# A change to a kernel

A Trainium2 kernel in raw Bass. Each change is traced through the code before it is run; then its result is given, and at the end why.

## The kernel

This version passes the check below. Parts that the changes do not touch are left out, as marked.

~~~python
from contextlib import ExitStack
import concourse.bass as bass
from concourse import mybir
F32 = mybir.dt.float32
F16 = mybir.dt.float16
BF16 = mybir.dt.bfloat16
I32 = mybir.dt.int32
ALU = mybir.AluOpType
ACT = mybir.ActivationFunctionType
X = mybir.AxisListType.X
P = 128
B, T, D = 4, 512, 512
E, F = 8, 2048
S = B * T
C = 640
MT = T // P
NT = S // P
KD = D // P
NF = F // P
NS = C // P
WIDE = 512
FULL = WIDE // P
REST = C - WIDE
PART = 32
PARTS = REST // PART
# ... lines 26 to 40 left out
SKIP = 4096.0
def need(eng, sem, value):
    if not isinstance(value, int) or value > 0:
        eng.wait_ge(sem, value)
def alone(eng, sem):
    eng.sem_inc(sem, 1)
class Chain:
    def __init__(self, eng, sem, base, steps):
        self.eng, self.sem, self.base, self.steps, self.n = eng, sem, base, steps, 0
    def step(self, ins):
        ins.then_inc(self.sem, 1)
        self.n += 1
# ... lines 53 to 59 stand in the diff
        def ps(name, shape, dt):
            return stack.enter_context(nc.psum_tensor(name, shape, dt))
        def sem(name):
            return stack.enter_context(nc.semaphore(name))
        x_t = x.rearrange("b (m p) d -> p (b m) d", p=P)
        ctx_t = ctx_in.rearrange("b (k p) n -> b p k n", p=P)
        out_t = out.rearrange("b (m p) d -> b p m d", p=P)
        out_rows = out.rearrange("b t d -> (b t) d")
# ... lines 68 to 73 stand in the diff
        w1_split = sb("w1_split", [P, 2, KD, F], F16)
        KB = 256
        region = sb("region", [P, 102 * KB], F32)
        def cut(start_kib, kib, dt=F32):
            piece = region[:, start_kib * KB:(start_kib + kib) * KB]
            return piece if dt == F32 else piece.bitcast(dt)
        w2_split = cut(0, 32, F16).rearrange("p (h f d) -> p h f d", h=2, f=NF)
        hidden = cut(32, 32, F16).rearrange("p (h f c) -> p h f c", h=2, f=NF)
        hidden_rest = cut(64, 8, F16).rearrange("p (h f r c) -> p h f r c", h=2, r=PARTS, f=NF)
        rest_rows = cut(64, 8, F16).rearrange("p (h n) -> p h n", h=2)[:, :, 0:NF * PART]
        xT = cut(72, 10, F16).rearrange("p (j c) -> p j c", j=2 * KD)
        x_slots = cut(82, 10, F16).rearrange("p (s c) -> p s c", s=NS)
        acc = cut(92, 10).rearrange("p (s d) -> p s d", s=NS)
# ... lines 87 to 91 left out
        xn_split = cut(80, 8, F16).rearrange("p (m h d) -> p m h d", m=MT, h=2)
        xnT = cut(88, 8).rearrange("p (m k t) -> p m k t", m=MT, k=KD)
        logits, prob, chosen, pos = (
            cut(96, 2)[:, j * NT * E:(j + 1) * NT * E].rearrange("p (i e) -> p i e", i=NT) for j in range(4))
# ... lines 96 to 104 left out
        warm = small[:, 7 * P:7 * P + 2]
# ... lines 106 to 115 left out
        ident16 = sb("ident16", [P, P], F16)
        before = sb("before", [P, P], F16)
        ones16 = sb("ones16", [P, P], F16)
        lower_e = sb("lower_e", [P, E, E], F32)
        slot_iota = sb("slot_iota", [P, C], F16)
        wg_sb = sb("wg_sb", [P, KD, E], F32)
        gains = sb("gains", [P, 2], F32)
        tanhs = sb("tanhs", [P, 2], F32)
# ... lines 124 to 128 left out
        std2 = sb("std2", [P, MT], F32)
        rstd = sb("rstd", [P, MT], F32)
        bn2 = sb("bn2", [P, 2, MT, 6], F32)
        mv2 = sb("mv2", [P, NT, 2], F32)
        shift = sb("shift", [P, NT], F32)
        var_eps2 = sb("var_eps2", [P, NT], F32)
        std_b = sb("std_b", [P, NT], F32)
        std2_b = sb("std2_b", [P, NT], F32)
        rstd_b = sb("rstd_b", [P, NT], F32)
        squares = sb("squares", [P, 2, KD], F32)
        norms = sb("norms", [P, 2], F32)
# ... lines 140 to 150 stand in the diff
        back_next = sb("back_next", [P, NS], I32)
        back_now = sb("back_now", [P, NS], I32)
        gate_next = sb("gate_next", [P, NS], F32)
        gate_now = sb("gate_now", [P, NS], F32)
        gate_rest = sb("gate_rest", [P, 2], F32)
        is_small = sb("is_small", [P, E], F32)
        top1 = sb("top1", [P, NF], F32)
        top2 = sb("top2", [P, KD], F32)
        peak = sb("peak", [P, 2], F32)
        peak_all = sb("peak_all", [P, 2], F32)
        unit = sb("unit", [P, 2], F32)
        w_scale = sb("w_scale", [P, 2], F32)
        w_unscale = sb("w_unscale", [P, 2], F32)
        above = cut(40, 4).rearrange("p (i e f) -> p i e f", i=NT, e=E)
        equal = cut(44, 4).rearrange("p (i e f) -> p i e f", i=NT, e=E)
# ... lines 166 to 168 left out
        xT_ps = ps("xT_ps", [P, 2 * KD, P], F16)
# ... lines 170 to 175 left out
        rest_idle = mm1[0][:, 0, 0:E]
# ... lines 177 to 179 left out
        rest_columns = cut(64, 8, F16).rearrange("p (h n) -> p h n", h=2)
        w2_rows = cut(0, 32, F16).rearrange("p (h n) -> p h n", h=2)
# ... lines 182 to 193 left out
        xT_banks = [xT_ps, mm2[0][:, :].bitcast(F16).rearrange("p (j t) -> p j t", j=2 * KD)]
        spare_ps = xT_ps[:, :, :].rearrange("p j t -> p (j t)").bitcast(F32)
        logit_ps = spare_ps[:, 0:NT * E].rearrange("p (i e) -> p i e", i=NT)
        tops_ps = spare_ps[0:JC, NT * E:NT * E + P]
        spread_ps = spare_ps[:, NT * E + P:NT * E + P + JC]
        place_ps = mm1[0][:, 0, 0:(NT + 1) * E].rearrange("p (i e) -> p i e", i=NT + 1)
        sums_ps = (mm1[1][:, 0, 0:KD], marks_ps[:, 0:KD])
        late_logit_ps = mm1[0][:, 1, 0:NT * E].rearrange("p (i e) -> p i e", i=NT)
        def first_onehot(i):
            if i < FIRST_KEPT:
                return cut(32, 8, F16)[:, i * C:(i + 1) * C]
            return cut(48, 16, F16)[:, (i - FIRST_KEPT) * C:(i - FIRST_KEPT + 1) * C]
        found_ps = marks_ps[:, 0:NS * 3].rearrange("p (s c) -> p s c", s=NS)
        names = """consts_in w1_in0 w1_in1 w1_in2 w1_in3 w2_in0 w2_in1
        w2_in2 w2_in3 rows_out split_out const_base consts tanh_ready prep
        var1 std1_ready centred x_up_ready x_mag_ready x_rounded xT_turned xqT_ready
# ... lines 210 to 216 stand in the diff
        q = {n: sem(n) for n in names}
        x_in = [sem(f"x_in{b}") for b in range(B)]
        ctx_in_sem = [sem(f"ctx_in{b}") for b in range(B)]
        w1_in = [q[f"w1_in{k}"] for k in range(KD)]
        w2_in = [q[f"w2_in{k}"] for k in range(KD)]
        x_upped = [sem(f"x_upped{b}") for b in range(B)]
        xq_ready = [sem(f"xq_ready{b}") for b in range(B)]
        c_upped = [sem(f"c_upped{b}") for b in range(B)]
        c_ready = [sem(f"c_ready{b}") for b in range(B)]
        split_ready = [sem(f"split_ready{b}") for b in range(B)]
        x_got = [sem(f"x_got{s}") for s in range(NS)]
# ... lines 228 to 234 stand in the diff
        def _(sp):
            for b in range(B):
                sp.dma_start(x_all[:, b * MT:(b + 1) * MT, :], x_t[:, b * MT:(b + 1) * MT, :]).then_inc(x_in[b], 16)
                sp.dma_start(ctx[b].rearrange("p (k n) -> p k n", k=KD), ctx_t[b]).then_inc(ctx_in_sem[b], 16)
            def load_w1(e, after):
                for k in range(KD):
                    if after is not None:
                        sp.wait_ge(q["w1_lo"], after + k + 1)
                    sp.dma_start(w1_stage[:, k, :], w1_t[e, :, k, :]).then_inc(w1_in[k], 16)
            def load_w2(e, after):
                for k in range(KD):
                    if after is not None:
# ... lines 247 to 264 left out
            def turn_slots(n):
                sp.wait_ge(q["mm1_done"], n * NF)
                alone(sp, q["sp_passed"])
                for s in range(NS):
# ... lines 269 to 275 left out
                    sp.dma_start_transpose(xT[:, :, s * P:(s + 1) * P], x_slots[:, s, :]).then_inc(xT_in[s], 16)
            sp.wait_ge(x_got[FULL], 16)
            sp.dma_start_transpose(xT[:, :, FULL * P:NS * P], x_slots[:, FULL, :]).then_inc(xT_in[FULL], 16)
            with nc.sync.Fori(0, E - 1) as e:
                load_w1(e + 1, e * KD)
                load_w2(e + 1, e * NF)
                turn_slots(e + 1)
        @block.gpsimd
        def _(pool):
            pool.dma_start(wg_sb[:, :, :], wg_t).then_inc(q["consts_in"], 16)
# ... lines 286 to 295 stand in the diff
            nc.gpsimd.affine_select(out=before[:, :], in_=before[:, :], compare_op=ALU.is_ge, fill=1.0, base=0,
                                    pattern=[[-1, P]], channel_multiplier=1)
            nc.gpsimd.affine_select(out=lower_e[:, :, :], in_=lower_e[:, :, :], compare_op=ALU.is_ge, fill=1.0,
# ... lines 299 to 305 stand in the diff
                return nc.gpsimd.tensor_tensor(parts, parts, scales.unsqueeze(2).broadcast_to([P, JC, P]), ALU.mult)
            def context_up(b):
                pool.wait_ge(q["c_up_ready"], b + 1)
                by_blocks(b, c_up[:, b, :]).then_inc(c_upped[b], 1)
            def context_down(b):
                pool.wait_ge(q["c_rounded"], b + 1)
                by_blocks(b, c_deq[:, b, :]).then_inc(c_ready[b], 1)
            def rows_by_blocks(b, scales):
                parts = xq[b % 2].rearrange("p (j n) -> p j n", n=P)
                return nc.gpsimd.tensor_tensor(parts, parts, scales.unsqueeze(2).broadcast_to([P, MT * KD, P]), ALU.mult)
# ... lines 316 to 321 left out
            def low_rows(b):
                pool.wait_ge(q["xn_hi"], 2 * b + 2)
                nc.gpsimd.tensor_tensor(xn_split[:, :, 1, :], xn[:, :, :], xn_split[:, :, 0, :],
                                        ALU.subtract).then_inc(split_ready[b], 2)
            nc.gpsimd.tensor_tensor(warm[:, 0:1], warm[:, 1:2], warm[:, 1:2], ALU.mult)
# ... lines 327 to 336 left out
            def weight_peak(j, n):
                pool.wait_ge(q[f"peak{j + 1}_in"], n)
                alone(pool, q["pool_passed"])
                nc.gpsimd.partition_all_reduce(peak_all[:, j:j + 1], peak[:, j:j + 1], P,
                                               bass.bass_isa.ReduceOp.max).then_inc(q[f"peak{j + 1}_out"], 1)
            def gather_x(n, first=False):
                pool.wait_ge(q["idx_ready"], n + 1)
                if not first:
                    for s in range(NS):
                        pool.wait_ge(xT_in[s], 16 * n)
                alone(pool, q["pool_passed"])
                for s in range(NS):
                    pool.indirect_dma_start(
                        x_slots[:, s, :], None, xsplit,
                        bass.IndirectOffsetOnAxis(ap=row_next[:, s:s + 1], axis=0)).then_inc(x_got[s], 16)
            def gather_acc():
                for s in range(NS):
                    pool.indirect_dma_start(
                        acc[:, s, :], None, out_rows,
                        bass.IndirectOffsetOnAxis(ap=row_next[:, s:s + 1], axis=0)).then_inc(acc_got[s], 16)
            def scatter(e, s):
                pool.wait_ge(q["combined"], e * NS + ORDER.index(s) + 2)
                alone(pool, q["pool_passed"])
                pool.indirect_dma_start(
                    out_rows, bass.IndirectOffsetOnAxis(ap=back_now[:, s:s + 1], axis=0), acc[:, s, :], None,
                    bounds_check=S - 1, oob_is_err=False).then_inc(rows_back[s], 16)
            pool.wait_ge(q["split_out"], 32 * B)
            gather_x(0, first=True)
# ... lines 365 to 371 stand in the diff
                weight_peak(1, e + 1)
                for s in ORDER[1:]:
                    scatter(e, s)
                for s in range(NS):
                    pool.wait_ge(rows_back[s], 16 * e + 16)
                    alone(pool, q["pool_passed"])
                gather_acc()
            for s in ORDER:
                scatter(E - 1, s)
            for s in range(NS):
                pool.wait_ge(rows_back[s], 16 * E)
        @block.tensor
        def _(pe):
# ... lines 385 to 393 left out
            def turn_x(b, ms=range(MT)):
                for m in ms:
# ... lines 396 to 398 left out
                    for k in range(KD):
                        mm = pe.transpose(turn_xs[m % 2][:, k, :], xq[b % 2][:, (m * KD + k) * P:(m * KD + k + 1) * P],
                                          ident32[:, :])
                    mm.then_inc(q["xT_turned"], 1)
            def attend(b, ms=range(MT)):
                for m in ms:
# ... lines 405 to 408 left out
                    for k in range(KD):
                        mm = pe.matmul(prod[i % len(prod)], xqT_of(b)[:, m, k, :], ctx[b][:, k * T:(k + 1) * T],
                                       start=(k == 0), stop=(k == KD - 1))
                    mm.then_inc(q["prod_done"], 1)
            def turn_norm(b, ms=range(MT)):
                for m in ms:
# ... lines 415 to 419 left out
                    for k in range(KD):
                        mm = pe.transpose(turn_ns[m % 2][:, k, :], xn[:, m, k * P:(k + 1) * P], ident32[:, :])
                    mm.then_inc(q["xnT_turned"], 1)
            def router(b, ms=range(MT)):
                for m in ms:
# ... lines 425 to 434 left out
                    for k in range(KD):
                        mm = pe.matmul(logits_of(g)[:, i, :], xnT[:, m, k, :], wg_sb[:, k, :],
                                       start=(k == 0), stop=(k == KD - 1))
                    mm.then_inc(q["logits_done"], 1)
# ... lines 439 to 441 left out
            def place(g):
                pe.wait_ge(q["chosen_ready"], g + 1)
                if g == 0:
                    pe.wait_ge(q["xqT_ready"], NT)
                else:
                    pe.wait_ge(q["place_read"], g)
                for j in range(*GROUPS[g]):
                    pe.matmul(place_ps[:, j, :], before[:, :], chosen16[:, j, :], start=(j == 0), stop=False,
                              skip_group_check=True)
                    mm = pe.matmul(place_ps[:, j + 1:NT + 1, :], ones16[:, :],
# ... lines 452 to 472 stand in the diff
                pe.wait_ge(q["first_list"], 1)
# ... lines 474 to 480 stand in the diff
                pe.wait_ge(x_got[s], 16)
                if s >= 2:
                    pe.wait_ge(xT_in[s - 2], 16)
                for j in range(2 * KD):
                    mm = pe.transpose(into[:, j, :], x_slots[:, s, j * P:(j + 1) * P], ident16[:, :])
                mm.then_inc(q["turned_slots"], 1)
            def keep_busy(n):
                pe.wait_ge(q["sums_read"], 2)
                pe.wait_ge(q["prod_read"], B * MT)
                for _ in range(n):
                    pe.matmul(mm2[1][:, :], ident16[:, :], slot_iota[:, 0:WIDE], start=True, stop=True)
# ... lines 492 to 578 left out
            def first_rest(c):
                with nc.tensor.Fori(0, NF) as f:
                    for k in range(KD):
                        for wh, xh in PASSES:
                            pe.matmul(rest1_flat[:, bass.ds(f * PART, PART)], w1_split[:, wh, k, bass.ds(f * P, P)],
                                      xT[:, xh * KD + k, bass.ds(c * PART + WIDE, PART)],
                                      start=(k == 0 and wh + xh == 0), stop=(k == KD - 1 and wh == 1))
            def second_rest(f, first):
                for hh, wh in PASSES:
                    pe.matmul(rest2, rest_columns[:, hh, bass.ds(f * P, P)], w2_rows[:, wh, bass.ds(f * D, D)],
                              start=(first and hh + wh == 0), stop=(hh == 1), skip_group_check=True)
            def first_rows():
                wide = F // PARTS
                for k in range(KD):
                    for wh, xh in PASSES:
                        for g in range(PARTS):
                            mm = pe.matmul(rest1_flat[PART * g:PART * (g + 1), :], xT[:, xh * KD + k, WIDE:WIDE + PART],
                                           w1_split[:, wh, k, wide * g:wide * (g + 1)],
                                           start=(k == 0 and wh + xh == 0), stop=(k == KD - 1 and wh == 1))
                return mm
            def turn_rows():
                for hh in range(2):
                    for j in range(NF // PARTS):
                        mm = pe.transpose(rest_turns[:, hh, j, :], rest_rows[:, hh, P * j:P * (j + 1)], ident16[:, :])
                return mm
            def second(e, s, last, first=0, end=NF, extra=None):
                if first == 0:
                    pe.wait_ge(q["combined"], e * NS + (1 if s < 2 else ORDER.index(s - 2) + 2))
                for f in range(first, end):
# ... lines 608 to 610 left out
                    for hh, wh in PASSES:
                        mm = pe.matmul(mm2[s % 2][:, :], hidden[:, hh, f, s * P:(s + 1) * P], w2_split[:, wh, f, :],
                                       start=(f == 0 and hh + wh == 0), stop=(f == NF - 1 and hh == 1))
                if end == NF:
                    mm.then_inc(q["mm2_done"], 1)
            def bump(name):
                pe.matmul(rest2[:, 0:E], ident16[:, :], ones16[:, 0:E], start=True, stop=True).then_inc(q[name], 1)
            def end_loop(name):
                pe.matmul(rest_idle, ident16[:, :], ones16[:, 0:E], start=True, stop=True).then_inc(q[name], 1)
# ... lines 620 to 633 left out
            def small_rest(e, last):
# ... lines 635 to 639 left out
                for j in range(NF // PARTS):
                    for hh, wh in PASSES:
                        for g in range(PARTS):
                            f = g * (NF // PARTS) + j
                            mm = pe.matmul(rest2[PART * g:PART * (g + 1), :], hidden_rest[:, hh, f, 0, :],
                                           w2_split[:, wh, f, :], start=(j == 0 and hh + wh == 0),
                                           stop=(j == NF // PARTS - 1 and hh == 1))
                mm.then_inc(q["rest2_done"], 1)
            def large_rest(e, last):
                with nc.tensor.Fori(1, PARTS) as c:
                    pe.wait_ge(q["rest_lo"], e * PARTS + c + 1)
                    alone(pe, q["pe_passed"])
# ... lines 652 to 657 left out
                with nc.tensor.Fori(1, NF) as f:
                    second_rest(f, False)
                end_loop("rest2_done")
            def expert(e, last):
                pe.wait_ge(q["w1_lo"], e * KD + KD)
                for s in range(FULL):
                    pe.wait_ge(xT_in[s], 16 * e + 16)
                for f in range(NF):
                    pe.wait_ge(q["hidden_done"], e * NF + f + 1)
                    for k in range(KD):
                        for wh, xh in PASSES:
# ... lines 669 to 676 stand in the diff
                pe.wait_ge(xT_in[FULL], 16 * e + 16)
                with pe.If(load <= WIDE):
                    no_rest(e, last)
                with pe.Else():
                    some_rest(e, last)
                    with pe.If(load <= WIDE + PART):
                        small_rest(e, last)
                    with pe.Else():
                        large_rest(e, last)
                second(e, 2, last)
                second(e, 3, last)
            pe.wait_ge(q["loads_ready"], 1)
            with nc.tensor.Fori(0, E - 1) as e:
                expert(e, False)
            expert(E - 1, True)
        @block.scalar
        def _(act):
# ... lines 694 to 755 left out
            def gain():
                act.wait_ge(q["consts_in"], 48)
                nc.scalar.activation(tanhs[:, :], gains[:, :], ACT.Tanh).then_inc(q["tanh_ready"], 1)
# ... lines 759 to 788 left out
            def exponents():
                act.wait_ge(q["exp_in"], 1)
                nc.scalar.activation(prob[:, :, :], prob[:, :, :], ACT.Exp).then_inc(q["exp_out"], 1)
# ... lines 792 to 945 left out
            with nc.scalar.Fori(0, E - 1) as e:
                expert(e, False)
            expert(E - 1, True)
        @block.vector
        def _(dve):
# ... lines 951 to 953 left out
            dve.sem_inc(q["found_read"], 1)
# ... lines 955 to 958 left out
            def over(ap, n):
                return ap.unsqueeze(len(ap.shape)).broadcast_to(list(ap.shape) + [n])
            def blocks(ap):
                return ap.rearrange("p (j d) -> p j d", d=P)
            def refine(ch, var, start, work, result):
                ch.step(V.reciprocal(work, start))
                ch.step(V.tensor_tensor(work, var, work, ALU.mult))
                ch.step(V.tensor_tensor(work, start, work, ALU.add))
                ch.step(V.reciprocal(work, work))
                ch.step(V.tensor_scalar(result, work, 2.0, None, ALU.mult))
            prep = Chain(dve, q["prep"], 0, None)
            def row_stats(b):
# ... lines 971 to 973 left out
                prep.step(last)
                for m in range(MT):
                    last = V.bn_aggr(mv[:, m, :], bn[:, m, :])
                prep.step(last)
                need(dve, q["centred"], b - 1)
                V.tensor_scalar(neg_mean[:, b % 2, :], mv[:, :, 0], -1.0, None, ALU.mult)
                V.tensor_scalar(var_eps[:, b % 2, :], mv[:, :, 1], EPS, None, ALU.add).then_inc(q["var1"], 1)
            def row_root(b):
                dve.wait_ge(q["std1_ready"], b + 1)
                refine(prep, var_eps[:, b % 2, :], std[:, b % 2, :], std2[:, :], rstd[:, :])
            def row_scales(b):
                dve.wait_ge(q["centred"], b + 1)
                by_row = over(rstd[:, :], KD)
                top = x_top.rearrange("p (m k) -> p m k", m=MT)
                prep.step(V.tensor_reduce(x_top, blocks(xq[b % 2]), X, ALU.max, apply_absolute_value=True))
                prep.step(V.tensor_tensor(top, top, by_row, ALU.mult))
                prep.step(V.tensor_scalar(x_safe, x_top, ACT_EPS, None, ALU.max))
                V.tensor_scalar(x_deq[:, b, :], x_safe, -1.0 / FP8_MAX, None, ALU.mult)
                prep.step(V.reciprocal(x_top, x_safe))
                V.scalar_tensor_tensor(x_up[:, b, :].rearrange("p (m k) -> p m k", m=MT), top, FP8_MAX, by_row,
                                       ALU.mult, ALU.mult).then_inc(q["x_up_ready"], 1)
            def context_top(b):
                dve.wait_ge(ctx_in_sem[b], 16)
                need(dve, q["ctop_turned"], b)
                V.tensor_reduce(c_top, blocks(ctx[b]), X, ALU.max, apply_absolute_value=True).then_inc(q["ctop"], 1)
            def context_most(b):
# ... lines 1000 to 1002 left out
                prep.step(V.tensor_reduce(c_most, tops_ps, X, ALU.max))
                V.tensor_scalar(c_most_diag, ident32[0:JC, 0:JC], c_most[:, 0:1], None, ALU.mult).then_inc(q["ctop_diag"], 1)
            def context_scales(b):
# ... lines 1006 to 1008 left out
                prep.step(V.reciprocal(c_up[:, b, :], c_all))
                V.tensor_scalar(c_deq[:, b, :], c_all, -1.0 / FP8_MAX, None, ALU.mult)
                V.tensor_scalar(c_up[:, b, :], c_up[:, b, :], FP8_MAX, None, ALU.mult).then_inc(q["c_up_ready"], 1)
            def context_up(b):
                dve.wait_ge(q["c_up_ready"], b + 1)
                V.tensor_tensor(blocks(ctx[b]), blocks(ctx[b]), over(c_up[:, b, :], P), ALU.mult).then_inc(c_upped[b], 1)
            def context_down(b):
                dve.wait_ge(q["c_rounded"], b + 1)
                V.tensor_tensor(blocks(ctx[b]), blocks(ctx[b]), over(c_deq[:, b, :], P), ALU.mult).then_inc(c_ready[b], 1)
            def snap_to(data, mag):
                prep.step(V.scalar_tensor_tensor(data, mag, SNAP_MIN, data, ALU.max, ALU.add))
            def snap_back(data, mag):
                return V.scalar_tensor_tensor(data, mag, SNAP_MIN, data, ALU.max, ALU.subtract)
# ... lines 1022 to 1030 left out
            def residual(b, ms=range(MT)):
                for m in ms:
# ... lines 1033 to 1035 left out
                    V.scalar_tensor_tensor(x_tile(b, m), prod[(b * MT + m) % len(prod)], tanhs[:, 0:1], x_tile(b, m),
                                           ALU.mult, ALU.add).then_inc(q["prod_read"], 1)
# ... lines 1038 to 1040 left out
                prep.step(last)
            def norm_var(g):
# ... lines 1043 to 1045 left out
                prep.step(last)
                V.tensor_scalar(var_eps2[:, i0:i1], mv2[:, i0:i1, 1], EPS, None, ALU.add).then_inc(q["var2"], 1)
            def norm_scale(g):
                tiles = slice(*NORMS[g])
                dve.wait_ge(q["std2_ready"], g + 1)
                refine(prep, var_eps2[:, tiles], std_b[:, tiles], std2_b[:, tiles], rstd_b[:, tiles])
                V.scalar_tensor_tensor(shift[:, tiles], mv2[:, tiles, 0], -1.0, rstd_b[:, tiles], ALU.mult,
                                       ALU.mult).then_inc(q["norm_scale"], 1)
            def low_rows(b, h):
                half = slice(2 * h, 2 * h + 2)
                dve.wait_ge(q["xn_hi"], 2 * b + h + 1)
                V.tensor_tensor(xn_split[:, half, 1, :], xn[:, half, :], xn_split[:, half, 0, :],
                                ALU.subtract).then_inc(split_ready[b], 1)
            def first_norm(j):
                dve.wait_ge(q["summed"], j + 1)
                V.tensor_reduce(norms[:, j:j + 1], sums_ps[j], X, ALU.add).then_inc(q["sums_read"], 1)
                dve.wait_ge(q["sums_read"], j + 1)
                alone(dve, q["norm_in"])
            def first_scale(j):
                dve.wait_ge(q["norm_out"], j + 1)
                u = unit[:, j:j + 1]
                prep.step(V.tensor_scalar(u, norms[:, j:j + 1], W_LEAST, None, ALU.max))
                prep.step(V.tensor_scalar(u.bitcast(I32), u.bitcast(I32), EXPONENT, None, ALU.bitwise_and))
                V.tensor_scalar(w_unscale[:, j:j + 1], u, 1.0 / NORM_TOP, None, ALU.mult)
                prep.step(V.reciprocal(w_scale[:, j:j + 1], u))
# ... lines 1071 to 1073 left out
            def w_peak(n, j):
                parts = (top1, top2)[j]
                V.tensor_reduce(peak[:, j:j + 1], parts[:, :], X, ALU.max).then_inc(q[f"peak{j + 1}_in"], 1)
            def w_scales(n, j, steps):
                ch = Chain(dve, q["scaling"], steps, SCALE_STEPS)
                dve.wait_ge(q[f"peak{j + 1}_out"], n)
                u = unit[:, j:j + 1]
                ch.step(V.tensor_scalar(u, peak_all[:, j:j + 1], W_LEAST, None, ALU.max))
                ch.step(V.tensor_scalar(u.bitcast(I32), u.bitcast(I32), EXPONENT, None, ALU.bitwise_and))
                V.tensor_scalar(w_unscale[:, j:j + 1], u, 1.0 / W_TOP, None, ALU.mult)
                ch.step(V.reciprocal(w_scale[:, j:j + 1], u))
                V.tensor_scalar(w_scale[:, j:j + 1], w_scale[:, j:j + 1], W_TOP, None,
                                ALU.mult).then_inc(q[f"scale{j + 1}_ready"], 1)
                ch.end()
            def peak_w1(n, i):
# ... lines 1089 to 1091 left out
                return V.tensor_reduce(top1[:, i:i + 1], part, X, ALU.max, apply_absolute_value=True)
            def peak_w2(n, k):
                dve.wait_ge(w2_in[k], 16 * n + 16)
                return V.tensor_reduce(top2[:, k:k + 1], w2_stage[:, WF * k:WF * (k + 1), :].rearrange(
                    "p f d -> p (f d)"), X, ALU.max, apply_absolute_value=True)
            def low_w1(n, k):
                dve.wait_ge(q["w1_hi"], n * KD + k + 1)
                V.scalar_tensor_tensor(w1_split[:, 1, k, :], w1_stage[:, k, :], w_scale[:, 0:1], w1_split[:, 0, k, :],
                                       ALU.mult, ALU.subtract).then_inc(q["w1_lo"], 1)
            def choose(g):
# ... lines 1102 to 1105 left out
                mine, other = over(logit, E), logit.unsqueeze(2).broadcast_to([P, n, E, E])
                V.tensor_tensor(above[:, tiles], other, mine, ALU.is_gt)
                prep.step(V.tensor_tensor(equal[:, tiles], other, mine, ALU.is_equal))
                prep.step(V.tensor_tensor(equal[:, tiles], equal[:, tiles],
                                          lower_e[:, :, :].unsqueeze(1).broadcast_to([P, n, E, E]), ALU.mult))
                prep.step(V.tensor_tensor(above[:, tiles], above[:, tiles], equal[:, tiles], ALU.add))
                prep.step(V.tensor_reduce(chosen[:, tiles, :], above[:, tiles], X, ALU.add))
                V.tensor_scalar(chosen16[:, tiles, :], chosen[:, tiles, :], 2.0, None,
                                ALU.is_lt).then_inc(q["chosen_ready"], 1)
                prep.step(V.tensor_scalar(chosen[:, tiles, :], chosen[:, tiles, :], 2.0, None, ALU.is_lt))
            def first_places(g):
                tiles = slice(*GROUPS[g])
                dve.wait_ge(q["placed"], g + 1)
                prep.step(V.scalar_tensor_tensor(slot_now[:, tiles], place_ps[:, tiles, 0], float(C), chosen[:, tiles, 0],
                                                 ALU.is_lt, ALU.mult))
                V.scalar_tensor_tensor(slot_now[:, tiles], place_ps[:, tiles, 0], 1.0, slot_now[:, tiles], ALU.add,
                                       ALU.mult).then_inc(q["place_read"], 1)
                dve.wait_ge(q["place_read"], g + 1)
            def first_onehots(i0, i1):
                for i in range(i0, i1):
                    if i == 0:
                        dve.wait_ge(q["xT_turned"], NT)
                    elif i == FIRST_KEPT:
                        dve.wait_ge(q["prod_done"], NT)
                    V.tensor_scalar(first_onehot(i), slot_iota[:, :], slot_now[:, i:i + 1], None,
                                    ALU.is_equal).then_inc(q["onehot_ready"], 1)
            def first_rows():
                dve.wait_ge(q["found_done"], NT)
                V.tensor_scalar(row_next[:, :], found_ps[:, :, 0], -1.0, 0.0, ALU.add, ALU.max).then_inc(q["idx_ready"], 1)
                prep.step(V.tensor_scalar(empty[:, :], found_ps[:, :, 0], 0.0, SKIP, ALU.is_equal, ALU.mult))
                V.scalar_tensor_tensor(back_next[:, :], found_ps[:, :, 0], -1.0, empty[:, :], ALU.add,
                                       ALU.add).then_inc(q["rows_found"], 1)
            def places():
# ... lines 1139 to 1146 stand in the diff
            def gates():
                dve.wait_ge(q["exp_out"], 1)
                prep.step(V.tensor_reduce(row_a[:, :], prob[:, :, :], X, ALU.add))
                prep.step(V.reciprocal(row_a[:, :], row_a[:, :]))
# ... lines 1151 to 1160 stand in the diff
                dve.wait_ge(q["found_read"], 2)
                prep.step(V.tensor_tensor(gate_next[:, :], found[:, :, 1], found[:, :, 2], ALU.add))
                prep.step(V.tensor_scalar(gate_next[:, :], gate_next[:, :], tanhs[:, 1:2], None, ALU.mult))
                prep.step(V.tensor_scalar(gate_next[:, :], gate_next[:, :], 1.0 / GATE_SCALE, None, ALU.mult))
# ... lines 1165 to 1190 stand in the diff
            row_stats(0)
            row_root(0)
            context_top(0)
            row_scales(0)
            row_stats(1)
            context_most(0)
            round_rows(0, 0)
            context_scales(0)
            context_top(1)
            round_rows(0, 1)
            context_most(1)
# ... lines 1202 to 1262 left out
            low_rows(3, 0)
            low_rows(3, 1)
            first_places(1)
            choose(2)
            first_onehots(8, 12)
            first_places(2)
            powers()
            first_onehots(12, 16)
            places()
            gates()
            first_rows()
# ... lines 1274 to 1290 stand in the diff
                    dve.wait_ge(q["w2_hi"], e * NF + f + 1)
                    V.scalar_tensor_tensor(w2_split[:, 1, f, :], w2_stage[:, f, :], w_scale[:, 1:2],
                                           w2_split[:, 0, f, :], ALU.mult, ALU.subtract).then_inc(q["w2_lo"], 1)
                    if not last:
                        ins = peak_w1(n, f)
                        if f == NF - 1:
                            ins.then_inc(q["peaked"], 1)
                            dve.wait_ge(q["peaked"], e * 2 + 1)
                            w_peak(n, 0)
                def combine(s):
                    dve.wait_ge(q["mm2_done"], e * FULL + s + 1)
                    V.scalar_tensor_tensor(acc[:, s, :], mm2[s % 2][:, :], gate_now[:, s:s + 1], acc[:, s, :],
                                           ALU.mult, ALU.add).then_inc(q["combined"], 1)
                def low_rest(c):
                    dve.wait_ge(q["rest_hi"], e * PARTS + c + 1)
                    V.scalar_tensor_tensor(rest_piece(1, c), rest1, 0.0, rest_piece(0, c),
                                           ALU.max, ALU.subtract).then_inc(q["rest_lo"], 1)
                def combine_rest():
                    dve.wait_ge(q["rest2_done"], e + 1)
                    ch = Chain(dve, q["rest_sum"], e * PARTS, PARTS)
                    ch.step(V.scalar_tensor_tensor(acc[:, FULL, :], rest2, gate_rest[:, 1:2], acc[:, FULL, :],
                                                   ALU.mult, ALU.add))
                    for g in range(PARTS):
                        ins = V.scalar_tensor_tensor(acc[0:PART, FULL, :], rest2[PART * g:PART * (g + 1), :],
                                                     gate_rest[0:PART, 0:1], acc[0:PART, FULL, :], ALU.mult, ALU.add)
                        if g < PARTS - 1:
                            ch.step(ins)
                        else:
                            ins.then_inc(q["combined"], 1)
                    ch.end()
                    dve.wait_ge(q["combined"], e * NS + ORDER.index(FULL) + 2)
                    alone(dve, q["rest2_read"])
                for s in range(NS):
                    dve.wait_ge(acc_got[s], 16 * e + 16)
                ch = Chain(dve, q["now_ready"], e * 3, 3)
                V.tensor_copy(back_now[:, :], back_next[:, :])
                ch.step(V.tensor_scalar(gate_now[:, :], gate_next[:, :], w_unscale[:, 0:1], w_unscale[:, 1:2],
                                        ALU.mult, ALU.mult))
                ch.step(V.tensor_tensor(gate_rest[:, 0:1], gate_now[:, FULL:NS], is_small[:, bass.ds(e, 1)], ALU.mult))
                ch.step(V.tensor_tensor(gate_rest[:, 1:2], gate_now[:, FULL:NS], gate_rest[:, 0:1], ALU.subtract))
                ch.end()
                if not last:
                    read_list(n)
                    w_scales(n, 0, e * 2 * SCALE_STEPS)
# ... lines 1335 to 1350 left out
                if not last:
                    w_scales(n, 1, e * 2 * SCALE_STEPS + SCALE_STEPS)
# ... lines 1353 to 1355 left out
            with nc.vector.Fori(0, E - 1) as e:
                expert(e, False)
            expert(E - 1, True)
_INS = ["x", "ctx_2048", "g_xattn", "g_ffn", "L0_ffn_Wg", "L0_ffn_w1", "L0_ffn_w2"]
def kernel(**inputs):
    import numpy as np
    import concourse.bacc as bacc
    from concourse.bass_utils import run_bass_kernel_spmd as run
    nc = bacc.Bacc("TRN2", target_bir_lowering=False, num_devices=1)
    arrays, args = {}, []
    for name in _INS:
        a = np.ascontiguousarray(np.swapaxes(inputs[name], 1, 2) if name == "ctx_2048" else inputs[name])
        arrays["in_" + name] = a
# ... lines 1369 to 1373 stand in the diff
~~~

## The check

Each version is built for the chip and then run in the instruction-level simulator with its race detector on. The run must end, and the outputs must be finite and agree with the reference within bounds. A version can fail by a data race, a semaphore race, a deadlock, NaN or inf, wrong values, a read of memory that it has not written, or a refusal by the build. The simulator fills memory that was never written with NaN and refuses most reads of bytes that still belong to an earlier tile.

## Change 1, to the kernel above

~~~diff
--- before.py
+++ after.py
@@ -53,7 +53,7 @@
         self.eng.wait_ge(self.sem, self.base + self.n)
     def end(self):
         assert self.n == self.steps, (self.n, self.steps)
-def build(nc, x, ctx_in, g_xattn, g_ffn, wg, w1, w2, out, xsplit):
+def build(nc, x, ctx_in, g_xattn, g_ffn, wg, w1, w2, out, xsplit, lists):
     with ExitStack() as stack:
         def sb(name, shape, dt):
             return stack.enter_context(nc.sbuf_tensor(name, shape, dt))
@@ -68,6 +68,8 @@
         xsplit_t = xsplit.rearrange("(b m p) c -> b p m c", p=P, m=MT)
         w1_t = w1.rearrange("e (k p) f -> e p k f", p=P)
         w2_t = w2.rearrange("e (f p) d -> e p f d", p=P)
+        lists_t = lists.rearrange("(e s p) c -> e p s c", p=P, s=NS)
+        lists_flat = lists.rearrange("(p r) c -> p (r c)", p=P)
         wg_t = wg.rearrange("(k p) e -> p k e", p=P)
         w1_stage = sb("w1_stage", [P, KD, F], F32)
         w2_stage = sb("w2_stage", [P, NF, D], F32)
@@ -140,11 +142,16 @@
         chosen16 = sb("chosen16", [P, NT, E], F16)
         loads = sb("loads", [P, E], I32)
         row_a = sb("row_a", [P, NT], F32)
-        slots = sb("slots", [P, E, NT], F32)
-        marks = sb("marks", [P, E, NT, 3], F16)
+        codes = sb("codes", [P, NT, E], F32)
+        first_code = sb("first_code", [P, E], F32)
+        marks = sb("marks", [P, NT, 3], F16)
+        notes = sb("notes", [P, 2, NT, 2], F32)
+        goals = sb("goals", [P, 2, NT], I32)
+        code_of = sb("code_of", [P, 2, NT], F32)
+        unused = sb("unused", [P, 2, NT], F32)
+        zeros = sb("zeros", [P, 2 * E * C // P], F32)
+        entries = sb("entries", [P, NS, 2], F32)
         slot_now = sb("slot_now", [P, NT], F32)
-        marks_now = sb("marks_now", [P, NT, 3], F16)
-        onehot = sb("onehot", [P, 2, C], F16)
         found = sb("found", [P, NS, 3], F32)
         empty = sb("empty", [P, NS], F32)
         row_next = sb("row_next", [P, NS], I32)
@@ -210,7 +217,7 @@
         ctop ctop_turned ctop_diag ctop_all c_kept c_up_ready c_mag_ready c_rounded
         squared summed sums_read norm_in norm_out prod_done prod_read rows_new var2 std2_ready norm_scale xn_ready xn_hi
         xnT_turned xnT_ready logits_done logits_read exp_in exp_out chosen_ready rows_found gates_found placed place_read loads_ready first_list listed
-        pool_passed dve_passed pe_passed picked onehot_ready found_done found_read idx_ready
+        notes_ready zeros_in lists_out entries_in pool_passed dve_passed pe_passed picked onehot_ready found_done found_read idx_ready
         peak1_in peak1_out peak2_in peak2_out scale1_ready scale2_ready scaling
         peaked now_ready w1_hi w1_lo w2_hi w2_lo mm1_done hidden_hi hidden_done mm2_done combined
         turned_slots sp_passed rest_first rest_turned rest_kept rest_more rest_hi rest_lo rest2_done rest2_read rest_sum""".split()
@@ -228,7 +235,7 @@
         acc_got = [sem(f"acc_got{s}") for s in range(NS)]
         xT_in = [sem(f"xT_in{s}") for s in range(NS)]
         rows_back = [sem(f"rows_back{s}") for s in range(NS)]
-        FIND_STEPS, SCALE_STEPS = 3, 3
+        FIND_STEPS, SCALE_STEPS = 2, 3
         WF = NF // KD
         block = stack.enter_context(nc.Block())
         @block.sync
@@ -286,10 +293,11 @@
             pool.dma_start(gains[:, 0:1], g_xattn.unsqueeze(0).broadcast_to([P, 1])).then_inc(q["consts_in"], 16)
             pool.dma_start(gains[:, 1:2], g_ffn.unsqueeze(0).broadcast_to([P, 1])).then_inc(q["consts_in"], 16)
             for t, v in ((ident32, 0.0), (ident16, 0.0), (before, 0.0), (ones16, 1.0), (ones32, 1.0), (lower_e, 0.0),
-                         (warm, 1.0)):
+                         (warm, 1.0), (zeros, 0.0)):
                 last = nc.gpsimd.memset(t[:], v)
             last.then_inc(q["const_base"], 1)
             pool.wait_ge(q["const_base"], 1)
+            pool.dma_start(lists_flat, zeros[:, :]).then_inc(q["zeros_in"], 16)
             for t in (ident32, ident16):
                 nc.gpsimd.affine_select(out=t[:, :], in_=t[:, :], compare_op=ALU.not_equal, fill=1.0, base=0,
                                         pattern=[[-1, P]], channel_multiplier=1)
@@ -299,7 +307,11 @@
                                     base=0, pattern=[[-1, E], [1, E]], channel_multiplier=0)
             nc.gpsimd.iota(slot_iota[:, :], [[1, C]], base=1, channel_multiplier=0,
                            allow_small_or_imprecise_dtypes=True)
-            nc.gpsimd.iota(marks[:, :, :, 0], [[0, E], [P, NT]], base=1, channel_multiplier=1,
+            nc.gpsimd.iota(first_code[:, :], [[C, E]], base=0, channel_multiplier=0,
+                           allow_small_or_imprecise_dtypes=True)
+            nc.gpsimd.iota(notes[:, :, :, 0], [[0, 2], [P, NT]], base=1, channel_multiplier=1,
+                           allow_small_or_imprecise_dtypes=True)
+            nc.gpsimd.iota(marks[:, :, 0], [[P, NT]], base=1, channel_multiplier=1,
                            allow_small_or_imprecise_dtypes=True).then_inc(q["consts"], 1)
             def by_blocks(b, scales):
                 parts = ctx[b].rearrange("p (j n) -> p j n", n=P)
@@ -365,7 +377,16 @@
             pool.wait_ge(q["rows_out"], 16 * B)
             pool.wait_ge(q["first_list"], 1)
             gather_acc()
+            pool.wait_ge(q["zeros_in"], 16)
+            pool.wait_ge(q["notes_ready"], 1)
+            for i in range(NT):
+                for w in range(2):
+                    pool.indirect_dma_start(
+                        lists, bass.IndirectOffsetOnAxis(ap=goals[:, w, i:i + 1], axis=0), notes[:, w, i, :], None,
+                        bounds_check=E * C - 1, oob_is_err=False).then_inc(q["lists_out"], 16)
+            pool.wait_ge(q["lists_out"], 16 * 2 * NT)
             with nc.gpsimd.Fori(0, E - 1) as e:
+                pool.dma_start(entries[:, :, :], lists_t[e + 1]).then_inc(q["entries_in"], 16)
                 weight_peak(0, e + 1)
                 gather_x(e + 1)
                 scatter(e, ORDER[0])
@@ -452,21 +473,13 @@
                                    chosen16[:, j:j + 1, :].broadcast_to([P, NT - j, E]), start=False,
                                    stop=(j == NT - 1), skip_group_check=True)
                 mm.then_inc(q["placed"], 1)
-            def find(n, i):
-                if i == 0:
-                    pe.wait_ge(q["found_read"], n + 1)
-                pe.wait_ge(q["onehot_ready"], n * NT + i + 1)
-                for s in range(NS):
-                    mm = pe.matmul(found_ps[:, s, :], onehot[:, i % 2, s * P:(s + 1) * P], marks_now[:, i, :],
-                                   start=(i == 0 and s == 0), stop=(i == NT - 1), skip_group_check=True)
-                mm.then_inc(q["found_done"], 1)
             def find_rows(i0, i1):
                 for i in range(i0, i1):
                     if i == 0:
                         pe.wait_ge(q["sums_read"], 2)
                     pe.wait_ge(q["onehot_ready"], i + 1)
                     for s in range(NS):
-                        mm = pe.matmul(found_ps[:, s, 0:1], first_onehot(i)[:, s * P:(s + 1) * P], marks[:, 0, i, 0:1],
+                        mm = pe.matmul(found_ps[:, s, 0:1], first_onehot(i)[:, s * P:(s + 1) * P], marks[:, i, 0:1],
                                        start=(i == 0 and s == 0), stop=(i == NT - 1), skip_group_check=True)
                     mm.then_inc(q["found_done"], 1)
             def find_gates():
@@ -474,7 +487,7 @@
                 pe.wait_ge(q["rows_found"], 1)
                 for i in range(NT):
                     for s in range(NS):
-                        mm = pe.matmul(found_ps[:, s, 1:3], first_onehot(i)[:, s * P:(s + 1) * P], marks[:, 0, i, 1:3],
+                        mm = pe.matmul(found_ps[:, s, 1:3], first_onehot(i)[:, s * P:(s + 1) * P], marks[:, i, 1:3],
                                        start=False, stop=(i == NT - 1), skip_group_check=True)
                 mm.then_inc(q["gates_found"], 1)
             def turn_slots(s, into):
@@ -669,8 +682,6 @@
                             mm = pe.matmul(products(f), w1_split[:, wh, k, f * P:(f + 1) * P], xT[:, xh * KD + k, 0:WIDE],
                                            start=(k == 0 and wh + xh == 0), stop=(k == KD - 1 and wh == 1))
                     mm.then_inc(q["mm1_done"], 1)
-                    if not last:
-                        find(e + 1, f)
                     if f == 1:
                         load = pe.value_load(loads[0:1, bass.ds(e, 1)], min_val=0, max_val=S)
                 second(e, 0, last)
@@ -1139,8 +1150,9 @@
                 dve.wait_ge(q["place_read"], len(GROUPS))
                 prep.step(V.scalar_tensor_tensor(chosen[:, :, :], place_ps[:, 0:NT, :], float(C), chosen[:, :, :],
                                                  ALU.is_lt, ALU.mult))
-                V.scalar_tensor_tensor(slots[:, :, :].rearrange("p e i -> p i e"), place_ps[:, 0:NT, :], 1.0,
-                                       chosen[:, :, :], ALU.add, ALU.mult)
+                prep.step(V.scalar_tensor_tensor(codes[:, :, :], place_ps[:, 0:NT, :], 1.0,
+                                                 first_code[:, :].unsqueeze(1).broadcast_to([P, NT, E]), ALU.add, ALU.add))
+                prep.step(V.tensor_tensor(codes[:, :, :], codes[:, :, :], chosen[:, :, :], ALU.mult))
             def powers():
                 prep.step(V.tensor_reduce(row_a[:, :], logits[:, :, :], X, ALU.max))
                 V.tensor_tensor(prob[:, :, :], logits[:, :, :], over(row_a[:, :], E), ALU.subtract).then_inc(q["exp_in"], 1)
@@ -1151,10 +1163,20 @@
                 prep.step(V.tensor_tensor(prob[:, :, :], prob[:, :, :], over(row_a[:, :], E), ALU.mult))
                 prep.step(V.scalar_tensor_tensor(prob[:, :, :], prob[:, :, :], GATE_SCALE, chosen[:, :, :], ALU.mult,
                                                  ALU.mult))
-                high = marks[:, :, :, 1].rearrange("p e i -> p i e")
-                prep.step(V.tensor_copy(high, prob[:, :, :]))
-                V.tensor_tensor(marks[:, :, :, 2].rearrange("p e i -> p i e"), prob[:, :, :], high,
-                                ALU.subtract).then_inc(q["first_list"], 1)
+                prep.step(V.tensor_copy(marks[:, :, 1], prob[:, :, 0]))
+                V.tensor_tensor(marks[:, :, 2], prob[:, :, 0], marks[:, :, 1], ALU.subtract).then_inc(q["first_list"], 1)
+            def notes_of_rows():
+                prep.step(V.tensor_reduce(code_of[:, 0, :], codes[:, :, :], X, ALU.max))
+                prep.step(V.tensor_reduce(code_of[:, 1, :], codes[:, :, :], X, ALU.add))
+                prep.step(V.tensor_tensor(code_of[:, 1, :], code_of[:, 1, :], code_of[:, 0, :], ALU.subtract))
+                for w in range(2):
+                    here = (above, equal)[w].rearrange("p i e f -> p (i e f)")[:, 0:NT * E].rearrange("p (i e) -> p i e", i=NT)
+                    prep.step(V.tensor_tensor(here, codes[:, :, :], over(code_of[:, w, :], E), ALU.is_equal))
+                    prep.step(V.tensor_tensor(here, here, prob[:, :, :], ALU.mult))
+                    V.tensor_reduce(notes[:, w, :, 1], here, X, ALU.add)
+                prep.step(V.tensor_scalar(unused[:, :, :], code_of[:, :, :], 0.0, SKIP, ALU.is_equal, ALU.mult))
+                V.scalar_tensor_tensor(goals[:, :, :], code_of[:, :, :], -1.0, unused[:, :, :], ALU.add,
+                                       ALU.add).then_inc(q["notes_ready"], 1)
             def first_gates():
                 dve.wait_ge(q["gates_found"], 1)
                 V.tensor_copy(found[:, :, 1:3], found_ps[:, :, 1:3]).then_inc(q["found_read"], 1)
@@ -1165,26 +1187,13 @@
             def list_loads():
                 V.tensor_scalar(is_small[:, :], place_ps[:, NT, :], float(WIDE + PART), None, ALU.is_le)
                 V.tensor_copy(loads[:, :], place_ps[:, NT, :]).then_inc(q["loads_ready"], 1)
-            def pick(n, steps):
-                V.tensor_copy(slot_now[:, :], slots[:, bass.ds(n, 1), :].rearrange("p o i -> p (o i)"))
-                V.tensor_copy(marks_now[:, :, :].rearrange("p i c -> p (i c)"),
-                              marks[:, bass.ds(n, 1), :, :].rearrange("p o i c -> p (o i c)")).then_inc(q["picked"], 1)
-                dve.wait_ge(q["picked"], steps)
-            def onehot_tile(n, i, free):
-                if free is not None:
-                    dve.wait_ge(q["found_done"], free)
-                V.tensor_scalar(onehot[:, i % 2, :], slot_iota[:, :], slot_now[:, i:i + 1], None,
-                                ALU.is_equal).then_inc(q["onehot_ready"], 1)
             def read_list(n):
                 ch = Chain(dve, q["listed"], (n - 1) * FIND_STEPS, FIND_STEPS)
-                dve.wait_ge(q["found_done"], n * NT + NT)
-                V.tensor_copy(found[:, :, :], found_ps).then_inc(q["found_read"], 1)
-                dve.wait_ge(q["found_read"], n + 2)
-                V.tensor_scalar(empty[:, :], found[:, :, 0], 0.0, SKIP, ALU.is_equal, ALU.mult)
-                ch.step(V.tensor_scalar(row_next[:, :], found[:, :, 0], -1.0, 0.0, ALU.add, ALU.max))
-                ch.step(V.tensor_tensor(gate_next[:, :], found[:, :, 1], found[:, :, 2], ALU.add))
-                V.scalar_tensor_tensor(back_next[:, :], found[:, :, 0], -1.0, empty[:, :], ALU.add, ALU.add)
-                ch.step(V.tensor_scalar(gate_next[:, :], gate_next[:, :], tanhs[:, 1:2], None, ALU.mult))
+                dve.wait_ge(q["entries_in"], 16 * n)
+                V.tensor_scalar(empty[:, :], entries[:, :, 0], 0.0, SKIP, ALU.is_equal, ALU.mult)
+                ch.step(V.tensor_scalar(row_next[:, :], entries[:, :, 0], -1.0, 0.0, ALU.add, ALU.max))
+                V.scalar_tensor_tensor(back_next[:, :], entries[:, :, 0], -1.0, empty[:, :], ALU.add, ALU.add)
+                ch.step(V.tensor_scalar(gate_next[:, :], entries[:, :, 1], tanhs[:, 1:2], None, ALU.mult))
                 V.tensor_scalar(gate_next[:, :], gate_next[:, :], 1.0 / GATE_SCALE, None,
                                 ALU.mult).then_inc(q["idx_ready"], 1)
                 ch.end()
@@ -1274,17 +1283,13 @@
             low_w1(0, 0)
             low_w1(0, 1)
             first_gates()
+            notes_of_rows()
             low_w1(0, 2)
             low_w1(0, 3)
             list_loads()
             def expert(e, last):
                 n = e + 1
-                if not last:
-                    pick(n, e + 1)
-                    onehot_tile(n, 0, n * NT - 1)
                 for f in range(NF):
-                    if not last and f + 1 < NT:
-                        onehot_tile(n, f + 1, n * NT + f)
                     dve.wait_ge(q["hidden_hi"], e * NF + f + 1)
                     V.scalar_tensor_tensor(hidden[:, 1, f, 0:WIDE], products(f), 0.0, hidden[:, 0, f, 0:WIDE],
                                            ALU.max, ALU.subtract).then_inc(q["hidden_done"], 1)
@@ -1369,5 +1374,6 @@
         args.append(nc.dram_tensor("in_" + name, a.shape, mybir.dt.from_np(a.dtype), kind="ExternalInput").ap())
     args.append(nc.dram_tensor("out_0", (B, T, D), F32, kind="ExternalOutput").ap())
     args.append(nc.dram_tensor("x_split", (S, 2 * D), F16, kind="Internal").ap())
+    args.append(nc.dram_tensor("lists", (E * C, 2), F32, kind="Internal").ap())
     build(nc, *args)
     return run(nc, [arrays], core_ids=[0]).results[0]["out_0"]
~~~

### Trace

1. The diff, hunk by hunk.
- `build` and the host code: a new Internal DRAM tensor `lists`, shape (E*C, 2) = (5120, 2) fp32, with views `lists_t` [8, 128, 5, 2] and `lists_flat` [128, 80].
- SBUF: `slots`, `marks_now` and `onehot` go. `marks` shrinks to [P, NT, 3]. New are `codes`, `first_code`, `notes`, `goals` (I32), `code_of`, `unused`, `zeros` [128, 80] and `entries` [128, 5, 2].
- Semaphores: `notes_ready zeros_in lists_out entries_in` are added. `FIND_STEPS` goes from 3 to 2.
- Pool start: memset of `zeros`, a DMA into `lists_flat`, iotas into `first_code`, `notes[..., 0]` and `marks[:, :, 0]`.
- Pool before the loop: 32 indirect scatters into `lists`. Inside the loop: a load of `entries`.
- PE: `find` and its call go. `marks` is re-indexed.
- DVE: `places` builds `codes`, `gates` fills `marks` for expert 0, `notes_of_rows` is new, `pick` and `onehot_tile` go, and `read_list` reads `entries`.

2. Shapes and space. 2*8*640/128 = 80, and `lists_flat` has r = 40, c = 2, so 80 on both sides. Removed bytes per partition: 512 + 768 + 96 + 2560 = 3936. Added: 512 + 32 + 96 + 256 + 3*128 + 320 + 40 = 1640. SBUF use shrinks.

3. Zeroing `lists`. `zeros` is the last memset and carries `const_base`. `pool.wait_ge(q["const_base"], 1)` precedes the DMA. The scatters follow `pool.wait_ge(q["zeros_in"], 16)`, so the zeros land first.

4. Iotas. `first_code` holds e*640. `notes[:, w, i, 0]` holds p + 128*i + 1. Only the last iota increments `consts`. The DVE lines that wait on `consts` are left out. The scatters read `notes[..., 0]` after Pool has passed `first_list` and `notes_ready`, both raised by DVE after `places` has read `first_code`.

5. `codes`. `places` computes (place + 1 + 640e) * chosen, with chosen zeroed where place >= 640. Range: 0, or 1 to 5120. Both steps are `prep.step`, and `step` ends in `wait_ge(self.sem, self.base + self.n)`, so each write completes before the next read. One PSUM tensor input per instruction is legal. Max gives the larger code, and sum minus max gives the smaller one or 0. A code of 0 gives goal -1 + 4096 = 4095.

6. Is 4095 out of range for this scatter? `bounds_check=E * C - 1` is 5119. The older scatter used `bounds_check=S - 1` = 2047, where 4095 is skipped. Here 4095 <= 5119, so it is written. Row 4095 = 6*640 + 255 is slot 255 of expert 6. The case arises only when a token loses a choice to capacity, that is when an expert gets more than 640 tokens. The mean load is 2048*2/8 = 512. The inputs are not printed, so this fault is data-dependent. If it occurs, several DMAs write row 4095 unordered or leave a wrong entry.

7. `notes` ordering. `V.tensor_reduce(notes[:, w, :, 1], ...)` has no increment. It is followed by `prep.step` on `unused` and by the `goals` instruction carrying `notes_ready`. The Trainium skill, "PSUM — Partial Sum Buffer", states that the VectorE queue is strict FIFO, and a waited step lies between. `above` and `equal` are reused as scratch at KiB 40 to 48 of `region`, inside `hidden` (32 to 64), and outside the first one-hots at 32 to 40 and 48 to 64. The first write to `hidden` needs `mm1_done`, which needs `w1_lo` >= 4. DVE raises that in `low_w1(0, 2)` and `low_w1(0, 3)`, after `notes_of_rows()`. This closes the overlap.

8. The 32 scatters share `lists_out`, and the only wait is for the full 16*2*16 = 512, which is unambiguous. All 32 name the whole of `lists` as destination with no wait between them. The rows differ apart from step 6. The five `scatter` DMAs into `out_rows` have the same form, but how the detector bounds an indirect write is not printed. It stays a possible race.

9. The `entries` load, trip by trip. Trip e loads `lists_t[e + 1]` and raises `entries_in` to 16(e+1). DVE `read_list(n)` with n = e+1 waits for 16n. Trip 0: 16, trip 3: 64, trip 6: 112. The counts match. Can trip e+1 overwrite `entries` before `read_list(e+1)` has read it? In trip e, Pool runs `gather_x(e + 1)`, which waits for `idx_ready` >= e+2. `first_rows` gives 1, and `read_list(n)` gives n+1 on its last instruction, after the second `ch.step` wait covers the reads of `entries`. So the next load is issued only after the read and after DVE's wait on `entries_in` has passed. Both the overwrite and an ambiguous count are closed.

10. Deadlock? Pool trip e issues the load first, then `weight_peak(0, e+1)` waits for `peak1_in`, which DVE raises in its f loop. By the printed lines, `def expert` begins with the f loop, then the `acc_got` waits, `read_list(n)` and `w_scales`. `read_list` needs only the load. `idx_ready` follows, then `gather_x`. Before the loop, Pool waits for `notes_ready`, which DVE raises after `first_gates`. That needs `gates_found` from PE, which depends on `first_list` and `rows_found`, both from DVE. No cycle appears.

11. Inside `read_list`. Two steps match `FIND_STEPS` = 2, with base (n-1)*2. `empty` is read by `back_next` after the first step's wait. `gate_next` is rewritten after the second wait. Can `row_next` be overwritten while `gather_acc` of the previous trip still reads it? DVE waits for `acc_got[s]` >= 16e+16 before `read_list`, which closes it. applies to slots 0 to 3: the gathers of `x_slots` 0 to 3 that read `row_next` precede `xT_in`, `mm1_done` and `hidden_hi`. `back_now` copies `back_next` before three waited steps. Empty slots read 0, giving row 0, back 4095 (skipped against 2047) and gate 0.

12. Waits removed. PE loses `found_read` >= n+1 and `onehot_ready`. DVE loses `picked`, `found_done` and `found_read` >= n+2. These guarded `found_ps`, `found`, `onehot`, `marks_now` and `slot_now`, none of which is touched in the loop now. `first_gates` still sees `found_read` = 1 + 1 = 2. Whether `marks_ps` shares a bank with the rest-path accumulators is in lines left out.

13. A neighbour: `gates` ends with the `marks[:, :, 2]` write reading `prob`. `notes_of_rows` only reads `prob`. For experts 1 to 7 the gate is now the fp32 value instead of a high and low fp16 pair, which is at least as accurate.

14. Weighing. No printed line gives a fault certain on every schedule. The possible ones, in order: the detector's treatment of the 32 unordered scatters into `lists`, then goal 4095 landing inside `lists` if any expert exceeds 640 tokens. The presence of `large_rest` for loads above 544 shows loads may run high, yet 640 sits well above 512. The riskiest new regular access is the reload of `entries`, closed by `pool.wait_ge(q["idx_ready"], n + 1)` in `gather_x`. The forecast is a pass, with a race or wrong values from overflow as the main alternatives.

Verdict before the run: it passes the check (chance of passing: 62 in 100).

### Result

The version failed with a data race.

~~~text
RaceCondition: Single-core race (core 0)
READ(region) without proper synchronization with prior op WRITE(region) that updates acc_got2 to 16, but this READ only waited on acc_got2 >= 0. The prior op is SDMA packets on SWDGE queue 0 (qPoolDynamic) engines 0,1,2,3,4,5,6,7,8,9,10,11,12,13,14,15 (#11 on engine 0).
Prior Instruction I-263 :  PL DMACopy out=[dt.float32@region_set+24576:[[26112, 128], [1, 512]]] in=[dt.float32@out_0_set:[[512, 2048], [1, 512]], dt.int32@row_next_set+2:[[5, 128], [1, 1]], R[Pool_last_index_261]] queue=qPoolDynamic mode=Copy oob_is_err=True cce_op=AluOpType.bypass single_packet=False ant_dge_precooked=False  update:S[acc_got2]+=16
Current Instruction I-4154 : DVE TensorTensor wait:S[prep]>=151 out=[dt.float32@region_set+10240:[[26112, 128], [1, 128]]] in=[dt.float32@region_set+10240:[[26112, 128], [1, 128]], dt.float32@region_set+24704:[[26112, 128], [1, 128]]] op=AluOpType.mult  update:S[prep]++1
~~~

## Trying a fix

The write is the gather into `acc[:, 2, :]`: `acc` starts at 92*256 = 23552, so slot 2 covers 24576 to 25087. The reader is DVE's `here * prob` in `notes_of_rows`; its output at 10240 is `above`, and its second input at 24704 is `prob`, at 96*256 + 128. Pool starts `gather_acc()` once `first_list` is 1. That increment used to mark the last use of `prob`, but the change added `notes_of_rows` after it, whose two products (`w` = 0 and 1) still read `prob`. Nothing orders the gather behind them. A repair must hold the first `gather_acc` until `notes_ready`, raised after both products. Moving that wait up suffices; delaying `first_list` instead would block `find_gates`, and therefore `first_gates`, ahead of `notes_of_rows`.

~~~diff
--- before.py
+++ after.py
@@ -376,8 +376,7 @@
             gather_x(0, first=True)
             pool.wait_ge(q["rows_out"], 16 * B)
-            pool.wait_ge(q["first_list"], 1)
+            pool.wait_ge(q["notes_ready"], 1)
             gather_acc()
             pool.wait_ge(q["zeros_in"], 16)
-            pool.wait_ge(q["notes_ready"], 1)
             for i in range(NT):
                 for w in range(2):
~~~

Each product is a waited `prep.step` before `notes_ready`, so both reads of `prob` end before the gather starts. Counts and space stay the same. `first_list` is implied, and Pool already had to pass `notes_ready` before its loop, while `acc_got` is first needed in `expert`, so no new cycle is seen. The unordered scatters into `lists`, and goal 4095 if an expert overflows, remain the main risks that the first race may have hidden. Chance of passing: 77 in 100.

The patched version passed the check.

The pass confirms that holding `gather_acc()` until `notes_ready` ends the race; the patched version was not run on a chip. It is a cure: both products are waited steps before that increment. It gives up the overlap of the first gather with `notes_of_rows`. The word "must" in the try was too strong: a copy of `prob` outside `region`, finished before `first_list` and read by `notes_of_rows` in its place, would also remove this overlap (not run). Goal 4095 stays in bounds.

## Why change 1 failed

The rule behind the message is that a read by one engine and a DMA write issued by another engine of the same bytes need an order, given by semaphores directly or through a chain of waits. In the passing kernel, `pool.wait_ge(q["first_list"], 1)` supplied it, because the last printed read of `prob` carried that increment.

A chip could be harmed too: if the gather lands first, `notes_of_rows` takes values of `out` for `prob` and can write them as gates into `lists` (not run).

The trace in hindsight. Step 13 closed the real fault in one line: "`notes_of_rows` only reads `prob`." It assumed a read is safe without asking who writes those bytes next under another name. Step 7 ran that overlap test for `above` and `equal` against `hidden`, but not for `prob`, though the printed `cut(96, 2)` lies inside `cut(92, 10)`.

Step 14's "No printed line gives a fault certain on every schedule" misled: the missing order stands on every schedule, though the damage depends on timing.

Step 8's suspicion was not the fault reported. The patched version keeps the 32 scatters with no wait between them and passes, which settles nothing about the chip. It also keeps the row 4095 fault of step 6, which remains open for inputs that overflow an expert. The byte sums of step 2 and the counts of step 9 hold.

To carry over. When a change adds a later access to a buffer cut from a shared region, compute its offsets against every other cut of that region. Then check that the next writer of any shared bytes is ordered after the new access, directly or through other waits, and not only after the old last one.
